# Embedding gather, two-layer pairwise interaction network, width pooling and three-layer MLP

A Trainium2 kernel in raw Bass, and a series of changes to it. Each change is traced through the code, then its result is given.

The kernel gathers 32 embedding fields for 1024 rows and works through 64 groups of four embedding columns, each group 32 slots long. For each group SyncE spreads the transposed fields through `spare` into `repeated` and `pairs`, VectorE multiplies them, and TensorE contracts five blocks into `maps_sum`, mostly while the previous group runs. In each slot TensorE fills one of four `inner` banks; ScalarE or VectorE, chosen by `OWNER`, evacuates it scaled by a field, and GpSimd folds the banks that ScalarE leaves in `scaled` into `fold4`. VectorE adds the ReLU of both layers into `pooled0_wide` and `pooled1_wide`, folds them over width, and TensorE and ScalarE run the top MLP. The engines are ordered against each other by counting semaphores, with `wait_ge` counts mostly computed from the group index `G` and the slot `k`.

## The inputs

The reference program's inputs, by name, type and shape:

~~~text
dense_ctx: float32 [1024, 16]
ids: int32 [1024, 32]
tbl_0: float32 [1000, 32]
tbl_1: float32 [125000, 32]
tbl_2: float32 [125000, 32]
tbl_3: float32 [12500, 32]
tbl_4: float32 [1000, 32]
tbl_5: float32 [125000, 32]
tbl_6: float32 [125000, 32]
tbl_7: float32 [1250, 32]
tbl_8: float32 [125000, 32]
tbl_9: float32 [1000, 32]
tbl_10: float32 [125000, 32]
tbl_11: float32 [125000, 32]
tbl_12: float32 [1250, 32]
tbl_13: float32 [1000, 32]
tbl_14: float32 [12500, 32]
tbl_15: float32 [1000, 32]
tbl_16: float32 [1250, 32]
tbl_17: float32 [12500, 32]
tbl_18: float32 [1250, 32]
tbl_19: float32 [1250, 32]
tbl_20: float32 [1250, 32]
tbl_21: float32 [12500, 32]
tbl_22: float32 [1000, 32]
tbl_23: float32 [1250, 32]
tbl_24: float32 [1000, 32]
tbl_25: float32 [1000, 32]
tbl_26: float32 [1000, 32]
tbl_27: float32 [12500, 32]
tbl_28: float32 [1250, 32]
tbl_29: float32 [1250, 32]
tbl_30: float32 [1250, 32]
tbl_31: float32 [12500, 32]
W_top1: float32 [272, 512]
b_top1: float32 [512]
W_top2: float32 [512, 256]
b_top2: float32 [256]
W_top3: float32 [256, 1]
L0_rec_filter_0: float32 [1, 1024, 128]
L0_rec_filter_1: float32 [1, 4096, 128]
~~~

## The kernel

This version passes the check below.

~~~python
import concourse.bass as bass
from concourse import mybir
from contextlib import ExitStack
BATCH, FIELDS, WIDTH, MAPS = 1024, 32, 32, 128
DENSE, HID1, HID2 = 16, 512, 256
P = 128
BATCH_TILES = BATCH // P
TILES = 4
GROUPS_OF_BT = WIDTH // TILES
GROUPS = BATCH_TILES * GROUPS_OF_BT
COLS = TILES * P
DIST = P // FIELDS
BLOCKS = 5
FULL = BLOCKS - 1
SPLIT_BLOCKS = 2
UNIT_H = COLS // MAPS
FILLS = FIELDS // UNIT_H
SLOTS = TILES * FILLS
RING = 4
OWNER = "XVSSVSVS"
DVE_UNITS = OWNER.count("V") * UNIT_H
ACT_BANKS = FILLS - OWNER.count("V")
FOLD_BANKS = OWNER.count("S")
CONTRACT_AT = [5, 9, 14, 19, 25]
TURN_AT = 10
BLOCK_HIGH_AFTER = [0, 5]
FIELDS_AFTER, LAST_HIGH_AFTER, MAPS_AFTER = 7, 21, 26
EARLY_AFTER, TURNED_AFTER = 8, 13
PAIRS_AFTER = [30, 1, 6, 12, 17]
BLOCK_LOW_AFTER = [1, 6]
LAST_LOW_AFTER, SPLIT_AFTER, POOL_MAPS_AFTER = 22, 28, 30
LANES_AFTER, LANES_SUM_AFTER, TOTAL_AFTER, POOL_TOTAL_AFTER = 4, 9, 14, 20
def slots_of(owners, end):
    if end < 0:
        return slots_of(owners, end + SLOTS) - slots_of(owners, SLOTS)
    return sum(OWNER[k % FILLS] in owners for k in range(end))
def positive(count):
    return not isinstance(count, int) or count > 0
def dlrm_tower(nc, dense, ids, tables, w_top1, b_top1, w_top2, b_top2, w_top3, filter0, filter1, out):
    fp32, fp32r, int32 = mybir.dt.float32, mybir.dt.float32r, mybir.dt.int32
    ALU, ACT, AX = mybir.AluOpType, mybir.ActivationFunctionType, mybir.AxisListType
    with ExitStack() as ctx:
        def sb(name, shape, dt=fp32):
            return ctx.enter_context(nc.sbuf_tensor(name, shape, dt))
        def pb(name, dt=fp32):
            return ctx.enter_context(nc.psum_tensor(name, [P, COLS], dt))
        def sem(name):
            return ctx.enter_context(nc.semaphore(name))
        identity = sb("identity", [P, P])
        field_match = sb("field_match", [P, FIELDS])
        pair_filter = sb("pair_filter", [P, FULL - SPLIT_BLOCKS, MAPS])
        split_high = sb("split_high", [P, SPLIT_BLOCKS, MAPS], fp32r)
        split_low = sb("split_low", [P, SPLIT_BLOCKS, MAPS], fp32r)
        last_high = sb("last_high", [P, MAPS], fp32r)
        last_filter = sb("last_filter", [P, MAPS], fp32r)
        takes_high = sb("takes_high", [P, 1])
        takes_low = sb("takes_low", [P, 1])
        filter1_full = sb("filter1_full", [P, FIELDS * MAPS])
        filter1_high = sb("filter1_high", [P, FIELDS * MAPS], fp32r)
        filter1_low = sb("filter1_low", [P, FIELDS * MAPS], fp32r)
        top1 = sb("top1", [P, 3, HID1])
        top2 = sb("top2", [P, HID1 // P, HID2])
        top3 = sb("top3", [P, HID2 // P])
        bias1 = sb("bias1", [P, HID1 // P])
        bias2 = sb("bias2", [P, HID2 // P])
        ids_all = sb("ids_all", [P, BATCH_TILES, FIELDS], int32)
        ids_now = sb("ids_now", [P, FIELDS], int32)
        gathered = sb("gathered", [P, FIELDS, WIDTH])
        embedded = sb("embedded", [P, FIELDS, BATCH_TILES * WIDTH])
        fields = sb("fields", [P, 2, TILES, FIELDS])
        early = sb("early", [P, FIELDS, TILES])
        early_t = sb("early_t", [P, P])
        repeated = sb("repeated", [P, COLS])
        pairs = sb("pairs", [P, BLOCKS, COLS])
        block_high = sb("block_high", [P, COLS], fp32r)
        block_low = sb("block_low", [P, COLS], fp32r)
        last_pairs = sb("last_pairs", [P, COLS], fp32r)
        maps_high = sb("maps_high", [P, 2, COLS], fp32r)
        maps_low = sb("maps_low", [P, 2, COLS], fp32r)
        pooled0 = gathered[:, :, :].rearrange("p f d -> p (f d)")
        lanes = sb("lanes", [P, 2, UNIT_H, COLS])
        lanes_half = sb("lanes_half", [P, 2 * COLS])
        lanes_sum = sb("lanes_sum", [P, COLS])
        scaled = sb("scaled", [P, 2, FOLD_BANKS * COLS])
        setup = scaled[:, :, :].rearrange("p j c -> p (j c)")
        pair_both = setup[:, 0:BLOCKS * 2 * MAPS].rearrange("p (t a n) -> p t a n", t=BLOCKS, a=2)
        pair_sum = setup[:, BLOCKS * 2 * MAPS:BLOCKS * 3 * MAPS].rearrange("p (t n) -> p t n", t=BLOCKS)
        last_low = setup[:, BLOCKS * 3 * MAPS:(BLOCKS * 3 + 1) * MAPS]
        extra = sb("extra", [P, 2, COLS])
        fold1 = sb("fold1", [P, 1024])
        fold2 = sb("fold2", [P, 512])
        fold3 = sb("fold3", [P, 256])
        fold4 = sb("fold4", [P, 2, COLS])
        total = sb("total", [P, COLS])
        pooled0_wide = sb("pooled0_wide", [P, BATCH_TILES * COLS])
        pooled1_wide = filter1_full
        pooled1 = sb("pooled1", [P, BATCH])
        dense_in = sb("dense_in", [P, BATCH_TILES, P])
        in_order = embedded[:, :, :].rearrange("p f c -> p (f c)")
        hidden1 = in_order[:, 0:HID1 // P * BATCH].rearrange("p (k b) -> p k b", b=BATCH)
        hidden2 = in_order[:, HID1 // P * BATCH:(HID1 + HID2) // P * BATCH].rearrange(
            "p (k b) -> p k b", b=BATCH)
        rest = in_order[:, (HID1 + HID2) // P * BATCH:]
        pooled1_t, dense_t = rest[:, 0:BATCH], rest[:, BATCH:2 * BATCH]
        y_row = pooled1[0:1, :]
        inner = [pb(f"inner{i}") for i in range(RING)]
        turned = [pb(f"turned{i}") for i in range(2)]
        maps_sum = [pb(f"maps_sum{i}") for i in range(2)]
        ids_loaded = sem("ids_loaded")
        filter0_loaded = sem("filter0_loaded")
        filter1_loaded = sem("filter1_loaded")
        top_loaded = sem("top_loaded")
        rows_gathered = sem("rows_gathered")
        embedded_ready = sem("embedded_ready")
        stored = sem("stored")
        identity_blank = sem("identity_blank")
        identity_ready = sem("identity_ready")
        match_ready = sem("match_ready")
        blanks_ready = sem("blanks_ready")
        pair_filter_ready = sem("pair_filter_ready")
        high_ready = sem("high_ready")
        low_ready = sem("low_ready")
        ids_ready = sem("ids_ready")
        fields_ready = sem("fields_ready")
        early_ready = sem("early_ready")
        fields_turned = sem("fields_turned")
        turned_copied = sem("turned_copied")
        turned_stored = sem("turned_stored")
        repeated_loaded = sem("repeated_loaded")
        moved_loaded = [sem(f"moved_loaded{t}") for t in range(BLOCKS)]
        pairs_ready = sem("pairs_ready")
        block_high_ready = sem("block_high_ready")
        block_low_ready = sem("block_low_ready")
        last_high_ready = sem("last_high_ready")
        last_low_ready = sem("last_low_ready")
        last_filter_steps = sem("last_filter_steps")
        block_contracted = sem("block_contracted")
        maps_high_ready = sem("maps_high_ready")
        maps_low_ready = sem("maps_low_ready")
        pooled0_added = sem("pooled0_added")
        inner_ready = sem("inner_ready")
        unit_added = sem("unit_added")
        bank_scaled = sem("bank_scaled")
        folded = sem("folded")
        lanes_halved = sem("lanes_halved")
        lanes_summed = sem("lanes_summed")
        pooled_folded = sem("pooled_folded")
        total_ready = sem("total_ready")
        pooled1_added = sem("pooled1_added")
        top_turned = sem("top_turned")
        top_turned_copied = sem("top_turned_copied")
        hidden_summed = sem("hidden_summed")
        hidden_ready = sem("hidden_ready")
        y_summed = sem("y_summed")
        y_ready = sem("y_ready")
        def load_pairs(queue):
            def load(block_, first, count, row, apart):
                src = bass.AP(tensor=filter0.tensor, offset=row * MAPS,
                              ap=[[(FIELDS + 1) * MAPS, count], [apart * MAPS, 2], [1, MAPS]])
                queue.dma_start(pair_both[first:first + count, block_, :, :], src).then_inc(filter0_loaded, 16)
            half = FIELDS // 2
            diagonal = bass.AP(tensor=filter0.tensor, offset=0, ap=[[(FIELDS + 1) * MAPS, FIELDS], [1, MAPS]])
            queue.dma_start(pair_both[0:FIELDS, 0, 0, :], diagonal).then_inc(filter0_loaded, 16)
            for s in range(1, half):
                at = s % DIST * FIELDS
                load(s // DIST, at, FIELDS - s, s, (FIELDS - 1) * s)
                i = FIELDS - s
                load(s // DIST, at + i, s, (FIELDS + 1) * i + FIELDS * (s - FIELDS), (FIELDS - 1) * (FIELDS - s))
            for copy in range(4):
                load(FULL, copy * half, half, half, (FIELDS - 1) * half)
        PAIR_LOADS = 1 + 2 * (FIELDS // 2 - 1) + 4
        mlp_steps = [(half, layer, o) for half in range(2) for layer, outs in ((1, HID1), (2, HID2))
                     for o in range(outs // P)]
        spare = nc.dram_tensor("spare", (2, 2 * FIELDS, COLS), fp32, kind="Internal").ap()
        block = ctx.enter_context(nc.Block())
        @block.sync
        def _(sp):
            sp.dma_start(ids_all[:, :, :], ids.rearrange("(t p) f -> p t f", p=P)).then_inc(ids_loaded, 16)
            sp.dma_start(filter1_full[:, :].rearrange("m (h n) -> m h n", h=FIELDS),
                         filter1.rearrange("o (h m) n -> m (o h) n", m=MAPS)).then_inc(filter1_loaded, 16)
            sp.wait_ge(blanks_ready, 2)
            load_pairs(sp)
            sp.wait_ge(blanks_ready, 4)
            for k in range(2):
                sp.dma_start(top1[:, k, :], w_top1[k * P:(k + 1) * P, :]).then_inc(top_loaded, 16)
            sp.dma_start(top1[0:DENSE, 2, :], w_top1[2 * P:2 * P + DENSE, :]).then_inc(top_loaded, 16)
            sp.dma_start(top2[:, :, :], w_top2.rearrange("(k p) n -> p k n", p=P)).then_inc(top_loaded, 16)
            sp.dma_start(top3[:, :], w_top3.rearrange("(k p) n -> p (k n)", p=P),
                         allow_slow_non_contiguous=True).then_inc(top_loaded, 16)
            sp.dma_start(bias1[:, :], b_top1.rearrange("(k p) -> p k", p=P),
                         allow_slow_non_contiguous=True).then_inc(top_loaded, 16)
            sp.dma_start(bias2[:, :], b_top2.rearrange("(k p) -> p k", p=P),
                         allow_slow_non_contiguous=True).then_inc(top_loaded, 16)
            sp.dma_start(dense_in[:, :, 0:DENSE],
                         dense.rearrange("(t p) f -> p t f", p=P)).then_inc(top_loaded, 16)
            def spread_group(G, par):
                base = spare[par, 0, 0:1]
                def rows(first, step, count):
                    return bass.AP(tensor=base.tensor, offset=base.offset + first * COLS,
                                   ap=[[step * COLS, count], [COLS, FIELDS], [1, COLS]])
                def write(copy):
                    sp.dma_start(spare[par, copy * FIELDS:(copy + 1) * FIELDS, :].rearrange(
                        "f (j s) -> (f j) s", s=P), early_t[:, :]).then_inc(turned_stored, 16)
                sp.wait_ge(turned_copied, G + 1)
                write(0)
                if positive(G):
                    sp.wait_ge(block_contracted, (G - 1) * BLOCKS + 1)
                write(1)
                sp.wait_ge(turned_stored, (G + 1) * 32)
                for t in range(FULL):
                    if t and positive(G):
                        sp.wait_ge(block_contracted, (G - 1) * BLOCKS + (t + 1))
                    sp.dma_start(pairs[:, t, :], rows(DIST * t, 1, DIST)).then_inc(moved_loaded[t], 16)
                if positive(G):
                    sp.wait_ge(pairs_ready, G * BLOCKS)
                sp.dma_start(repeated[:, :], rows(0, 0, DIST)).then_inc(repeated_loaded, 16)
                if positive(G):
                    sp.wait_ge(last_low_ready, G)
                sp.dma_start(pairs[0:2 * FIELDS, FULL, :], rows(DIST * FULL, 0, 2)).then_inc(moved_loaded[FULL], 16)
            def batch_tile(bt, more):
                for g in range(GROUPS_OF_BT):
                    spread_group(bt * GROUPS_OF_BT + g, g % 2)
            batch_tile(0, True)
            with sp.Fori(1, BATCH_TILES) as bt:
                sp.wait_ge(rows_gathered, (bt + 1) * (16 * FIELDS))
                sp.dma_start(embedded[:, :, bass.ds(bt * WIDTH, WIDTH)],
                             gathered[:, :, :]).then_inc(embedded_ready, 16)
                batch_tile(bt, True)
            sp.wait_ge(y_ready, 2)
            sp.dma_start(out.rearrange("b o -> o b"), y_row[0:1, :]).then_inc(stored, 16)
            sp.wait_ge(stored, 16)
        @block.gpsimd
        def _(pool):
            nc.gpsimd.memset(identity[:, :], 1.0).then_inc(identity_blank, 1)
            pool.wait_ge(identity_blank, 1)
            nc.gpsimd.affine_select(out=identity[:, :], in_=identity[:, :], compare_op=ALU.is_equal,
                                    fill=0.0, base=0, pattern=[[-1, P]],
                                    channel_multiplier=1).then_inc(identity_ready, 1)
            def next_ids(bt):
                pool.wait_ge(ids_ready, bt) if positive(bt) else None
                nc.gpsimd.tensor_copy(ids_now[:, :], ids_all[:, bass.ds(bt, 1), :].rearrange(
                    "p t f -> p (t f)")).then_inc(ids_ready, 1)
                pool.wait_ge(ids_ready, bt + 1)
            def gather(f, landing):
                pool.indirect_dma_start(landing[:, f, 0:WIDTH], None, tables[f][:, :],
                                        bass.IndirectOffsetOnAxis(ap=ids_now[:, f:f + 1], axis=0)
                                        ).then_inc(rows_gathered, 16)
            def fold_tile(group, j, par):
                tile = group * TILES + j
                pool.wait_ge(bank_scaled, group * (TILES * ACT_BANKS) + (j + 1) * ACT_BANKS)
                if positive(tile):
                    pool.wait_ge(folded, tile * 4)
                nc.gpsimd.tensor_tensor(fold1[:, :], scaled[:, j % 2, 0:1024], scaled[:, j % 2, 1024:2048],
                                        ALU.add).then_inc(folded, 1)
                pool.wait_ge(folded, tile * 4 + 1)
                nc.gpsimd.tensor_tensor(fold2[:, :], fold1[:, 0:512], fold1[:, 512:1024],
                                        ALU.add).then_inc(folded, 1)
                pool.wait_ge(folded, tile * 4 + 2)
                nc.gpsimd.tensor_tensor(fold3[:, :], fold2[:, 0:256], fold2[:, 256:512],
                                        ALU.add).then_inc(folded, 1)
                pool.wait_ge(folded, tile * 4 + 3)
                if positive(group - 1):
                    pool.wait_ge(total_ready, group - 1)
                nc.gpsimd.tensor_tensor(fold4[:, par, j * MAPS:(j + 1) * MAPS], fold3[:, 0:MAPS],
                                        fold3[:, MAPS:2 * MAPS], ALU.add).then_inc(folded, 1)
            def batch_tile(bt, more):
                if more:
                    pool.wait_ge(rows_gathered, (bt + 1) * (16 * FIELDS))
                    if positive(bt):
                        pool.wait_ge(embedded_ready, bt * 16)
                    next_ids(bt + 1)
                for g in range(GROUPS_OF_BT):
                    for j in range(TILES):
                        fold_tile(bt * GROUPS_OF_BT + g, j, g % 2)
                        n = g * TILES + j
                        for f in range(3 * n // 2, 3 * (n + 1) // 2):
                            if more and f < FIELDS:
                                gather(f, gathered)
            pool.wait_ge(ids_loaded, 16)
            next_ids(0)
            for f in range(FIELDS):
                gather(f, embedded)
            batch_tile(0, True)
            with pool.Fori(1, BATCH_TILES - 1) as bt:
                batch_tile(bt, True)
            batch_tile(BATCH_TILES - 1, False)
        @block.scalar
        def _(act):
            act.wait_ge(filter1_loaded, 16)
            nc.scalar.activation(filter1_high[:, :], filter1_full[:, :], ACT.Copy).then_inc(high_ready, 1)
            act.wait_ge(pair_filter_ready, 1)
            nc.scalar.activation(split_high[:, :, :], pair_sum[:, 0:SPLIT_BLOCKS, :],
                                 ACT.Copy).then_inc(high_ready, 1)
            nc.scalar.activation(last_high[:, :], pair_sum[:, FULL, :], ACT.Copy).then_inc(high_ready, 1)
            def rows_of(G):
                return embedded[:, :, bass.ds(G * TILES, TILES)].rearrange("p f j -> p j f")
            def fields_can_be_taken(G):
                if positive(G // GROUPS_OF_BT):
                    act.wait_ge(embedded_ready, G // GROUPS_OF_BT * 16)
                if positive(G - 1):
                    act.wait_ge(unit_added, (G - 1) * (TILES * DVE_UNITS))
                    act.wait_ge(bank_scaled, (G - 1) * (TILES * ACT_BANKS))
            def take_fields(G, par):
                nc.scalar.activation(fields[:, par, :, :], rows_of(G), ACT.Copy).then_inc(fields_ready, 1)
            def early_can_be_taken(G):
                if positive(G // GROUPS_OF_BT):
                    act.wait_ge(embedded_ready, G // GROUPS_OF_BT * 16)
                if positive(G):
                    act.wait_ge(fields_turned, G)
            def take_early(G):
                nc.scalar.activation(early[:, :, :], embedded[:, :, bass.ds(G * TILES, TILES)],
                                     ACT.Copy).then_inc(early_ready, 1)
            def take_block_high(G, t):
                act.wait_ge(pairs_ready, G * BLOCKS + (t + 1))
                if positive(G * BLOCKS + t):
                    used = G * BLOCKS + t if t else (G - 1) * BLOCKS + SPLIT_BLOCKS
                    act.wait_ge(block_contracted, used)
                nc.scalar.activation(block_high[:, :], pairs[:, t, :], ACT.Copy).then_inc(block_high_ready, 1)
            def take_last_high(G):
                act.wait_ge(pairs_ready, (G + 1) * BLOCKS)
                if positive(G):
                    act.wait_ge(block_contracted, G * BLOCKS)
                nc.scalar.activation(last_pairs[0:2 * FIELDS, :], pairs[0:2 * FIELDS, FULL, :],
                                     ACT.Copy).then_inc(last_high_ready, 1)
            def take_turned(G):
                act.wait_ge(fields_turned, G + 1)
                if positive(G):
                    act.wait_ge(turned_stored, G * 32)
                nc.scalar.activation(early_t[:, :], turned[0][:, 0:P], ACT.Copy).then_inc(turned_copied, 1)
            def take_maps(G, par):
                act.wait_ge(block_contracted, (G + 1) * BLOCKS)
                if positive(G - 1):
                    act.wait_ge(inner_ready, (G - 1) * SLOTS)
                nc.scalar.activation(maps_high[:, par, :], maps_sum[par][:, :],
                                     ACT.Relu).then_inc(maps_high_ready, 1)
            def group(G, par, more1, more2):
                for k in range(SLOTS):
                    j, b = k // FILLS, k % FILLS
                    if OWNER[b] == "V":
                        continue
                    if b == 0 and positive(G * TILES + (j - 1)):
                        act.wait_ge(folded, G * (TILES * 4) + ((j - 2) * 4 + 1))
                        act.wait_ge(unit_added, G * (TILES * DVE_UNITS) + ((j - 2) * DVE_UNITS + UNIT_H))
                    if more1 and k == FIELDS_AFTER:
                        fields_can_be_taken(G + 1)
                    if more2 and k == EARLY_AFTER:
                        early_can_be_taken(G + 2)
                    act.wait_ge(inner_ready, G * SLOTS + (k + 1))
                    for c in range(UNIT_H):
                        h = b * UNIT_H + c
                        if OWNER[b] == "X":
                            dst = extra[:, j % 2, c * MAPS:(c + 1) * MAPS]
                        else:
                            at = OWNER[:b].count("S") * COLS + c * MAPS
                            dst = scaled[:, j % 2, at:at + MAPS]
                        last = nc.scalar.activation(dst, inner[k % RING][:, c * MAPS:(c + 1) * MAPS],
                                                    ACT.Copy, scale=fields[:, par, j, h:h + 1])
                    last.then_inc(bank_scaled, 1)
                    if more1 and k == FIELDS_AFTER:
                        take_fields(G + 1, 1 - par)
                    if more1 and k == LAST_HIGH_AFTER:
                        take_last_high(G + 1)
                    if more1 and k == MAPS_AFTER:
                        take_maps(G + 1, 1 - par)
                    if more1 and k in BLOCK_HIGH_AFTER:
                        take_block_high(G + 1, BLOCK_HIGH_AFTER.index(k))
                    if more2 and k == EARLY_AFTER:
                        take_early(G + 2)
                    if more2 and k == TURNED_AFTER:
                        take_turned(G + 2)
            act.wait_ge(rows_gathered, 16 * FIELDS)
            take_early(0)
            take_fields(0, 0)
            take_turned(0)
            early_can_be_taken(1)
            take_early(1)
            take_turned(1)
            for t in range(SPLIT_BLOCKS):
                take_block_high(0, t)
            take_last_high(0)
            take_maps(0, 0)
            group(0, 0, True, True)
            group(1, 1, True, True)
            with act.Fori(1, GROUPS // 2 - 1) as pair:
                group(pair * 2, 0, True, True)
                group(pair * 2 + 1, 1, True, True)
            group(GROUPS - 2, 0, True, False)
            group(GROUPS - 1, 1, False, False)
            act.wait_ge(top_loaded, 16 * 8)
            for n, (half, layer, o) in enumerate(mlp_steps):
                act.wait_ge(hidden_summed, n + 1)
                dst, bias = (hidden1, bias1) if layer == 1 else (hidden2, bias2)
                nc.scalar.activation(dst[:, o, half * 512:(half + 1) * 512], inner[n % RING][:, :],
                                     ACT.Relu, bias=bias[:, o:o + 1]).then_inc(hidden_ready, 1)
            for half in range(2):
                act.wait_ge(y_summed, half + 1)
                nc.scalar.activation(y_row[0:1, half * 512:(half + 1) * 512], turned[half][0:1, :],
                                     ACT.Copy).then_inc(y_ready, 1)
        @block.vector
        def _(dve):
            nc.vector.memset(pair_both[:, 0, 1, :], 0.0).then_inc(blanks_ready, 1)
            nc.vector.memset(pair_both[:, FULL, :, :], 0.0).then_inc(blanks_ready, 1)
            dve.wait_ge(identity_ready, 1)
            nc.vector.tensor_reduce(field_match[:, :], identity[:, :].rearrange("p (q f) -> p f q", f=FIELDS),
                                    AX.X, ALU.add).then_inc(match_ready, 1)
            dve.wait_ge(match_ready, 1)
            nc.vector.tensor_reduce(takes_high[:, :], field_match[:, 0:FIELDS // 2], AX.X,
                                    ALU.add).then_inc(last_filter_steps, 1)
            nc.vector.tensor_reduce(takes_low[:, :], field_match[:, FIELDS // 2:FIELDS], AX.X,
                                    ALU.add).then_inc(last_filter_steps, 1)
            nc.vector.memset(dense_in[:, :, :], 0.0).then_inc(blanks_ready, 1)
            nc.vector.memset(top1[:, 2, :], 0.0).then_inc(blanks_ready, 1)
            nc.vector.memset(last_pairs[2 * FIELDS:P, :].bitcast(fp32), 0.0).then_inc(last_filter_steps, 1)
            nc.vector.memset(pooled0_wide[:, :], 0.0).then_inc(pooled0_added, 1)
            dve.wait_ge(high_ready, 1)
            nc.vector.tensor_tensor(filter1_low[:, :], filter1_full[:, :],
                                    filter1_high[:, :].bitcast(fp32), ALU.subtract).then_inc(low_ready, 1)
            dve.wait_ge(low_ready, 1)
            nc.vector.memset(pooled1_wide[:, :], 0.0).then_inc(pooled1_added, 1)
            dve.wait_ge(filter0_loaded, 16 * PAIR_LOADS)
            nc.vector.tensor_tensor(pair_sum[:, :, :], pair_both[:, :, 0, :], pair_both[:, :, 1, :],
                                    ALU.add).then_inc(pair_filter_ready, 1)
            if SPLIT_BLOCKS < FULL:
                kept = pair_both[:, SPLIT_BLOCKS:FULL, :, :]
                nc.vector.tensor_tensor(pair_filter[:, :, :], kept[:, :, 0, :], kept[:, :, 1, :],
                                        ALU.add).then_inc(pair_filter_ready, 1)
            dve.wait_ge(high_ready, 2)
            dve.wait_ge(pair_filter_ready, 1)
            nc.vector.tensor_tensor(split_low[:, :, :], pair_sum[:, 0:SPLIT_BLOCKS, :],
                                    split_high[:, :, :].bitcast(fp32), ALU.subtract).then_inc(low_ready, 1)
            dve.wait_ge(high_ready, 3)
            nc.vector.tensor_tensor(last_low[:, :], pair_sum[:, FULL, :], last_high[:, :].bitcast(fp32),
                                    ALU.subtract).then_inc(last_filter_steps, 1)
            dve.wait_ge(last_filter_steps, 4)
            nc.vector.tensor_scalar(last_low[:, :], last_low[:, :], takes_low[:, 0:1], None,
                                    ALU.mult).then_inc(last_filter_steps, 1)
            dve.wait_ge(last_filter_steps, 5)
            nc.vector.scalar_tensor_tensor(out=last_filter[:, :], in0=last_high[:, :].bitcast(fp32),
                                           scalar=takes_high[:, 0:1], in1=last_low[:, :],
                                           op0=ALU.mult, op1=ALU.add).then_inc(last_filter_steps, 1)
            def make_pairs(G, t):
                rows = slice(0, P if t < FULL else 2 * FIELDS)
                dve.wait_ge(repeated_loaded, (G + 1) * 16)
                dve.wait_ge(moved_loaded[t], (G + 1) * 16)
                nc.vector.tensor_tensor(pairs[rows, t, :], pairs[rows, t, :], repeated[rows, :],
                                        ALU.mult).then_inc(pairs_ready, 1)
            def take_block_low(G, t):
                dve.wait_ge(block_high_ready, G * SPLIT_BLOCKS + (t + 1))
                if positive(G * BLOCKS + t):
                    used = G * BLOCKS + t if t else (G - 1) * BLOCKS + SPLIT_BLOCKS
                    dve.wait_ge(block_contracted, used)
                nc.vector.tensor_tensor(block_low[:, :], pairs[:, t, :], block_high[:, :].bitcast(fp32),
                                        ALU.subtract).then_inc(block_low_ready, 1)
            def take_last_low(G):
                dve.wait_ge(last_high_ready, G + 1)
                rows = slice(FIELDS, 2 * FIELDS)
                nc.vector.tensor_tensor(last_pairs[rows, :], pairs[rows, FULL, :],
                                        last_pairs[rows, :].bitcast(fp32), ALU.subtract).then_inc(last_low_ready, 1)
            def split_maps(G, par):
                dve.wait_ge(maps_high_ready, G + 1)
                nc.vector.scalar_tensor_tensor(out=maps_low[:, par, :], in0=maps_sum[par][:, :], scalar=0.0,
                                               in1=maps_high[:, par, :].bitcast(fp32), op0=ALU.max,
                                               op1=ALU.subtract).then_inc(maps_low_ready, 1)
            def pool_maps(G, par):
                dve.wait_ge(maps_high_ready, G + 1)
                dve.wait_ge(pooled0_added, G + 1)
                acc = pooled0_wide[:, bass.ds(G // GROUPS_OF_BT * COLS, COLS)]
                nc.vector.scalar_tensor_tensor(out=acc, in0=maps_sum[par][:, :], scalar=0.0, in1=acc,
                                               op0=ALU.max, op1=ALU.add).then_inc(pooled0_added, 1)
            def halve_lanes(G, par):
                dve.wait_ge(unit_added, (G + 1) * (TILES * DVE_UNITS))
                nc.vector.tensor_tensor(lanes_half[:, :].rearrange("p (a n) -> p a n", a=2),
                                        lanes[:, par, 0:2, :], lanes[:, par, 2:4, :],
                                        ALU.add).then_inc(lanes_halved, 1)
            def sum_lanes(G):
                dve.wait_ge(lanes_halved, G + 1)
                nc.vector.tensor_tensor(lanes_sum[:, :], lanes_half[:, 0:COLS], lanes_half[:, COLS:2 * COLS],
                                        ALU.add).then_inc(lanes_summed, 1)
            def sum_total(G, par):
                dve.wait_ge(lanes_summed, G + 1)
                dve.wait_ge(folded, (G + 1) * (TILES * 4))
                nc.vector.tensor_tensor(total[:, :], lanes_sum[:, :], fold4[:, par, :],
                                        ALU.add).then_inc(total_ready, 1)
            def pool_total(G):
                dve.wait_ge(total_ready, G + 1)
                dve.wait_ge(pooled1_added, G + 1)
                acc = pooled1_wide[:, bass.ds(G // GROUPS_OF_BT * COLS, COLS)]
                nc.vector.scalar_tensor_tensor(out=acc, in0=total[:, :], scalar=0.0, in1=acc,
                                               op0=ALU.max, op1=ALU.add).then_inc(pooled1_added, 1)
            def group(G, par, more1, more2, folds=(), fold=None):
                folds = list(folds)
                for k in range(SLOTS):
                    j, b = k // FILLS, k % FILLS
                    if OWNER[b] != "V":
                        continue
                    n_before = OWNER[:b].count("V") * UNIT_H
                    if n_before == 0:
                        dve.wait_ge(bank_scaled, G * (TILES * ACT_BANKS) + (j * ACT_BANKS + 1))
                        if positive(G - 1):
                            dve.wait_ge(lanes_halved, G - 1)
                    dve.wait_ge(inner_ready, G * SLOTS + (k + 1))
                    for c in range(UNIT_H):
                        h = b * UNIT_H + c
                        acc = lanes[:, par, c, j * MAPS:(j + 1) * MAPS]
                        before = extra[:, j % 2, c * MAPS:(c + 1) * MAPS] if n_before == 0 else acc
                        if n_before:
                            dve.wait_ge(unit_added, G * (TILES * DVE_UNITS)
                                        + (j * DVE_UNITS + n_before + c - UNIT_H + 1))
                        nc.vector.scalar_tensor_tensor(out=acc, in0=inner[k % RING][:, c * MAPS:(c + 1) * MAPS],
                                                       scalar=fields[:, par, j, h:h + 1], in1=before,
                                                       op0=ALU.mult, op1=ALU.add).then_inc(unit_added, 1)
                    if folds and k not in (LANES_AFTER, LANES_SUM_AFTER, TOTAL_AFTER, POOL_TOTAL_AFTER):
                        wide, narrow, bt = folds.pop(0)
                        fold(wide, narrow, bt, bt + 1)
                    if positive(G) and k == LANES_AFTER:
                        halve_lanes(G - 1, 1 - par)
                    if positive(G) and k == LANES_SUM_AFTER:
                        sum_lanes(G - 1)
                    if positive(G) and k == TOTAL_AFTER:
                        sum_total(G - 1, 1 - par)
                    if positive(G) and k == POOL_TOTAL_AFTER:
                        pool_total(G - 1)
                    if more1 and k in PAIRS_AFTER[1:]:
                        make_pairs(G + 1, PAIRS_AFTER.index(k))
                    if more1 and k in BLOCK_LOW_AFTER:
                        take_block_low(G + 1, BLOCK_LOW_AFTER.index(k))
                    if more1 and k == LAST_LOW_AFTER:
                        take_last_low(G + 1)
                    if more1 and k == SPLIT_AFTER:
                        split_maps(G + 1, 1 - par)
                    if more1 and k == POOL_MAPS_AFTER:
                        pool_maps(G + 1, 1 - par)
                    if more2 and k == PAIRS_AFTER[0]:
                        make_pairs(G + 2, 0)
            for t in range(BLOCKS):
                make_pairs(0, t)
                if t < SPLIT_BLOCKS:
                    take_block_low(0, t)
            take_last_low(0)
            split_maps(0, 0)
            pool_maps(0, 0)
            make_pairs(1, 0)
            group(0, 0, True, True)
            group(1, 1, True, True)
            with dve.Fori(1, GROUPS // 2 - 1) as pair:
                group(pair * 2, 0, True, True)
                group(pair * 2 + 1, 1, True, True)
            def fold_pooled(wide, narrow, first, end):
                v = wide[:, first * COLS:end * COLS].rearrange("p (t j n) -> p t n j", j=TILES, n=P)
                nc.vector.tensor_reduce(narrow[:, first * P:end * P].rearrange("p (t n) -> p t n", n=P), v,
                                        AX.X, ALU.add).then_inc(pooled_folded, 1)
            def copy_turned(half):
                for src, dst in ((0, pooled1_t), (1, dense_t)):
                    dve.wait_ge(top_turned, half * 2 + src + 1)
                    nc.vector.tensor_copy(dst[:, half * 512:(half + 1) * 512],
                                          turned[src][:, :]).then_inc(top_turned_copied, 1)
            group(GROUPS - 2, 0, True, False)
            dve.wait_ge(pooled0_added, GROUPS + 1)
            half_tiles = BATCH_TILES // 2
            group(GROUPS - 1, 1, False, False,
                  [(wide, narrow, bt) for wide, narrow in ((pooled0_wide, pooled0), (pooled1_wide, pooled1))
                   for bt in range(half_tiles)], fold_pooled)
            copy_turned(0)
            halve_lanes(GROUPS - 1, 1)
            fold_pooled(pooled0_wide, pooled0, half_tiles, BATCH_TILES)
            sum_lanes(GROUPS - 1)
            fold_pooled(pooled1_wide, pooled1, half_tiles, BATCH_TILES - 1)
            sum_total(GROUPS - 1, 1)
            pool_total(GROUPS - 1)
            dve.wait_ge(pooled1_added, GROUPS + 1)
            fold_pooled(pooled1_wide, pooled1, BATCH_TILES - 1, BATCH_TILES)
            copy_turned(1)
        @block.tensor
        def _(pe):
            def turn_fields(G):
                pe.wait_ge(early_ready, G + 1)
                if positive(G):
                    pe.wait_ge(turned_copied, G)
                nc.tensor.transpose(turned[0][:, 0:P], early[:, :, :].rearrange("p f j -> p (f j)"),
                                    identity[:, :]).then_inc(fields_turned, 1)
            def contract(G, t, par):
                if t == 0 and positive(G - 1):
                    pe.wait_ge(maps_low_ready, G - 1)
                    pe.wait_ge(pooled0_added, G)
                if t < SPLIT_BLOCKS:
                    pe.wait_ge(block_low_ready, G * SPLIT_BLOCKS + (t + 1))
                    nc.tensor.matmul(maps_sum[par][:, :], split_high[:, t, :], block_low[:, :],
                                     start=(t == 0), stop=False)
                    nc.tensor.matmul(maps_sum[par][:, :], split_low[:, t, :], block_high[:, :],
                                     start=False, stop=False)
                    last = nc.tensor.matmul(maps_sum[par][:, :], split_high[:, t, :], block_high[:, :],
                                            start=False, stop=False)
                else:
                    pe.wait_ge(pairs_ready, G * BLOCKS + (t + 1))
                    last = nc.tensor.matmul(maps_sum[par][:, :], pair_filter[:, t - SPLIT_BLOCKS, :], pairs[:, t, :],
                                            start=(t == 0), stop=False)
                last.then_inc(block_contracted, 1)
            def contract_last(G, par):
                pe.wait_ge(last_low_ready, G + 1)
                nc.tensor.matmul(maps_sum[par][:, :], last_filter[:, :], last_pairs[:, :], start=False,
                                 stop=True).then_inc(block_contracted, 1)
            def group(G, par, more1, more2):
                pe.wait_ge(maps_low_ready, G + 1)
                for k in range(SLOTS):
                    j, b = k // FILLS, k % FILLS
                    if more1 and k in CONTRACT_AT[:FULL]:
                        contract(G + 1, CONTRACT_AT.index(k), 1 - par)
                    if more1 and k == CONTRACT_AT[FULL]:
                        contract_last(G + 1, 1 - par)
                    if more2 and k == TURN_AT:
                        turn_fields(G + 2)
                    if positive(G * SLOTS + (k - RING + 1)):
                        if OWNER[(k - RING) % FILLS] == "V":
                            pe.wait_ge(unit_added, G * (TILES * DVE_UNITS)
                                       + slots_of("V", k - RING + 1) * UNIT_H)
                        else:
                            pe.wait_ge(bank_scaled, G * (TILES * ACT_BANKS) + slots_of("SX", k - RING + 1))
                    high = maps_high[:, par, j * P:(j + 1) * P]
                    low = maps_low[:, par, j * P:(j + 1) * P]
                    cols = slice(b * COLS, (b + 1) * COLS)
                    y = inner[k % RING]
                    nc.tensor.matmul(y[:, :], low, filter1_high[:, cols], start=True, stop=False)
                    nc.tensor.matmul(y[:, :], high, filter1_low[:, cols], start=False, stop=False)
                    nc.tensor.matmul(y[:, :], high, filter1_high[:, cols], start=False,
                                     stop=True).then_inc(inner_ready, 1)
            pe.wait_ge(identity_ready, 1)
            turn_fields(0)
            turn_fields(1)
            pe.wait_ge(pair_filter_ready, 2)
            pe.wait_ge(low_ready, 2)
            for t in range(FULL):
                contract(0, t, 0)
            pe.wait_ge(last_filter_steps, 6)
            contract_last(0, 0)
            group(0, 0, True, True)
            group(1, 1, True, True)
            with pe.Fori(1, GROUPS // 2 - 1) as pair:
                group(pair * 2, 0, True, True)
                group(pair * 2 + 1, 1, True, True)
            group(GROUPS - 2, 0, True, False)
            group(GROUPS - 1, 1, False, False)
            pe.wait_ge(top_loaded, 16 * 8)
            pe.wait_ge(unit_added, GROUPS * TILES * DVE_UNITS)
            pe.wait_ge(bank_scaled, GROUPS * TILES * ACT_BANKS)
            for half in range(2):
                pe.wait_ge(pooled_folded, 8 + 3 * half)
                if half:
                    pe.wait_ge(top_turned_copied, 2)
                for src in range(2):
                    for j in range(TILES):
                        bt = half * TILES + j
                        a = pooled1[:, bt * P:(bt + 1) * P] if src == 0 else dense_in[:, bt, :]
                        last = nc.tensor.transpose(turned[src][:, j * P:(j + 1) * P], a, identity[:, :])
                    last.then_inc(top_turned, 1)
                pe.wait_ge(top_turned_copied, 2 * (half + 1))
                cols = slice(half * 512, (half + 1) * 512)
                for n, (of_half, layer, o) in enumerate(mlp_steps):
                    if of_half != half:
                        continue
                    if n >= RING:
                        pe.wait_ge(hidden_ready, n - RING + 1)
                    if layer == 1:
                        terms = [(top1[:, k, o * P:(o + 1) * P], rhs[:, cols])
                                 for k, rhs in enumerate((pooled0, pooled1_t, dense_t))]
                    else:
                        pe.wait_ge(hidden_ready, n - o)
                        terms = [(top2[:, k, o * P:(o + 1) * P], hidden1[:, k, cols]) for k in range(HID1 // P)]
                    for k, (w, x) in enumerate(terms):
                        last = nc.tensor.matmul(inner[n % RING][:, :], w, x, start=(k == 0),
                                                stop=(k == len(terms) - 1))
                    last.then_inc(hidden_summed, 1)
            for half in range(2):
                pe.wait_ge(hidden_ready, len(mlp_steps) // 2 * (half + 1))
                for k in range(HID2 // P):
                    last = nc.tensor.matmul(turned[half][0:1, :], top3[:, k:k + 1],
                                            hidden2[:, k, half * 512:(half + 1) * 512],
                                            start=(k == 0), stop=(k == HID2 // P - 1))
                last.then_inc(y_summed, 1)
_INS = (["dense_ctx", "ids"] + [f"tbl_{f}" for f in range(FIELDS)]
        + ["W_top1", "b_top1", "W_top2", "b_top2", "W_top3", "L0_rec_filter_0", "L0_rec_filter_1"])
def kernel(**inputs):
    import numpy as _np
    import concourse.bacc as _bacc
    from concourse import mybir as _mybir
    from concourse.bass_utils import run_bass_kernel_spmd as _run
    nc = _bacc.Bacc("TRN2", target_bir_lowering=False, num_devices=1)
    arrays, ap = {}, {}
    for name in _INS:
        a = _np.ascontiguousarray(inputs[name])
        arrays[f"in_{name}"] = a
        ap[name] = nc.dram_tensor(f"in_{name}", a.shape, _mybir.dt.from_np(a.dtype), kind="ExternalInput").ap()
    out = nc.dram_tensor("out_y", (BATCH, 1), _mybir.dt.float32, kind="ExternalOutput").ap()
    dlrm_tower(nc, ap["dense_ctx"], ap["ids"], [ap[f"tbl_{f}"] for f in range(FIELDS)], ap["W_top1"],
               ap["b_top1"], ap["W_top2"], ap["b_top2"], ap["W_top3"], ap["L0_rec_filter_0"],
               ap["L0_rec_filter_1"], out)
    r = _run(nc, [arrays], core_ids=[0])
    return r.results[0]["out_y"]
~~~

## The check

Each version is built for the chip and then run in the instruction-level simulator with its race detector on. The run must end, and the outputs must be finite and agree with the reference within bounds. A version can fail by a data race (a PSUM bank conflict among them), a semaphore race, a deadlock, NaN or inf, wrong values, a read of memory that it has not written, or a refusal by the build. The simulator fills memory that was never written with NaN and refuses most reads of bytes that still belong to an earlier tile.

## Change 1, to the kernel above

~~~diff
--- before.py
+++ after.py
@@ -21,15 +21,15 @@
 DVE_UNITS = OWNER.count("V") * UNIT_H
 ACT_BANKS = FILLS - OWNER.count("V")
 FOLD_BANKS = OWNER.count("S")
-CONTRACT_AT = [5, 9, 14, 19, 25]
+CONTRACT_AT = [7, 11, 15, 20, 25]
 TURN_AT = 10
-BLOCK_HIGH_AFTER = [0, 5]
+BLOCK_HIGH_AFTER = [0, 7]
 FIELDS_AFTER, LAST_HIGH_AFTER, MAPS_AFTER = 7, 21, 26
 EARLY_AFTER, TURNED_AFTER = 8, 13
-PAIRS_AFTER = [30, 1, 6, 12, 17]
-BLOCK_LOW_AFTER = [1, 6]
-LAST_LOW_AFTER, SPLIT_AFTER, POOL_MAPS_AFTER = 22, 28, 30
-LANES_AFTER, LANES_SUM_AFTER, TOTAL_AFTER, POOL_TOTAL_AFTER = 4, 9, 14, 20
+PAIRS_AFTER = [30, 1, 12, 17, 20]
+BLOCK_LOW_AFTER = [4, 9]
+LAST_LOW_AFTER, SPLIT_AFTER, POOL_MAPS_AFTER = 22, 28, 12
+LANES_AFTER, LANES_SUM_AFTER, TOTAL_AFTER, POOL_TOTAL_AFTER = 6, 14, 20, 25
 def slots_of(owners, end):
     if end < 0:
         return slots_of(owners, end + SLOTS) - slots_of(owners, SLOTS)
@@ -528,8 +528,8 @@
                         take_last_low(G + 1)
                     if more1 and k == SPLIT_AFTER:
                         split_maps(G + 1, 1 - par)
-                    if more1 and k == POOL_MAPS_AFTER:
-                        pool_maps(G + 1, 1 - par)
+                    if k == POOL_MAPS_AFTER:
+                        pool_maps(G, par)
                     if more2 and k == PAIRS_AFTER[0]:
                         make_pairs(G + 2, 0)
             for t in range(BLOCKS):
@@ -538,7 +538,6 @@
                     take_block_low(0, t)
             take_last_low(0)
             split_maps(0, 0)
-            pool_maps(0, 0)
             make_pairs(1, 0)
             group(0, 0, True, True)
             group(1, 1, True, True)
@@ -555,7 +554,7 @@
                     nc.vector.tensor_copy(dst[:, half * 512:(half + 1) * 512],
                                           turned[src][:, :]).then_inc(top_turned_copied, 1)
             group(GROUPS - 2, 0, True, False)
-            dve.wait_ge(pooled0_added, GROUPS + 1)
+            dve.wait_ge(pooled0_added, GROUPS)
             half_tiles = BATCH_TILES // 2
             group(GROUPS - 1, 1, False, False,
                   [(wide, narrow, bt) for wide, narrow in ((pooled0_wide, pooled0), (pooled1_wide, pooled1))
~~~

The change moves `pool_maps(G, par)` into group G at slot 12, drops the call before the first group, lowers the wait on `pooled0_added` to `GROUPS`, and shifts other slot positions. Two things are to be checked: whether the last `pool_maps` write to `pooled0_wide` completes before the `fold_pooled` that reads it, and whether the new slot positions leave no cycle of waits between the engines.

`pool_maps(63, 1)` is issued at slot 12 of the last group and writes batch tile 7's columns of `pooled0_wide`. The wait for `GROUPS` is met by the memset and 63 calls, 1 + 63 = 64, and the eight folds inside that group read tiles 0 to 3. After it, `halve_lanes` waits for `unit_added` at 64 * 48 = 3072. The last of those units belongs to slot 30, behind `pool_maps(63, 1)` on VectorE's strict FIFO queue, so the write is complete before tiles 4 to 7 are folded.

Inside a group the waits run ScalarE 0, VectorE 4, TensorE 7 for block 0; then ScalarE 7, VectorE 9, TensorE 11. `make_pairs` at 12 and 17 feeds `contract` at 15 and 20. VectorE 20, ScalarE 21, VectorE 22, TensorE 25, ScalarE 26 and VectorE 28 finish the next maps. Every slot belongs to the engine that uses it, and every arrow points forward. `contract(G, 0)` waits for `pooled0_added` at G, the count after `pool_maps(G - 2)` in an earlier group. SyncE's loads for the group after next wait for nothing later than VectorE 22, ahead of `make_pairs` at 30. No circle closes.

Verdict: it passes the check.

Result: the version passed the check.

## Change 2, to the kernel above

This one passes the check and is taken as given; a later change starts from it.

~~~diff
--- before.py
+++ after.py
@@ -52,6 +52,7 @@
         split_high = sb("split_high", [P, SPLIT_BLOCKS, MAPS], fp32r)
         split_low = sb("split_low", [P, SPLIT_BLOCKS, MAPS], fp32r)
         last_high = sb("last_high", [P, MAPS], fp32r)
+        last_low = sb("last_low", [P, MAPS])
         last_filter = sb("last_filter", [P, MAPS], fp32r)
         takes_high = sb("takes_high", [P, 1])
         takes_low = sb("takes_low", [P, 1])
@@ -198,27 +199,29 @@
                 def rows(first, step, count):
                     return bass.AP(tensor=base.tensor, offset=base.offset + first * COLS,
                                    ap=[[step * COLS, count], [COLS, FIELDS], [1, COLS]])
-                def write(copy):
+                sp.wait_ge(turned_copied, G + 1)
+                if positive(G - 1):
+                    sp.wait_ge(repeated_loaded, (G - 1) * 16)
+                    for t in range(BLOCKS):
+                        sp.wait_ge(moved_loaded[t], (G - 1) * 16)
+                for copy in range(2):
                     sp.dma_start(spare[par, copy * FIELDS:(copy + 1) * FIELDS, :].rearrange(
                         "f (j s) -> (f j) s", s=P), early_t[:, :]).then_inc(turned_stored, 16)
-                sp.wait_ge(turned_copied, G + 1)
-                write(0)
-                if positive(G):
-                    sp.wait_ge(block_contracted, (G - 1) * BLOCKS + 1)
-                write(1)
                 sp.wait_ge(turned_stored, (G + 1) * 32)
-                for t in range(FULL):
-                    if t and positive(G):
-                        sp.wait_ge(block_contracted, (G - 1) * BLOCKS + (t + 1))
-                    sp.dma_start(pairs[:, t, :], rows(DIST * t, 1, DIST)).then_inc(moved_loaded[t], 16)
                 if positive(G):
                     sp.wait_ge(pairs_ready, G * BLOCKS)
                 sp.dma_start(repeated[:, :], rows(0, 0, DIST)).then_inc(repeated_loaded, 16)
+                for t in range(FULL):
+                    if positive(G):
+                        sp.wait_ge(block_contracted, (G - 1) * BLOCKS + (t + 1))
+                    sp.dma_start(pairs[:, t, :], rows(DIST * t, 1, DIST)).then_inc(moved_loaded[t], 16)
                 if positive(G):
                     sp.wait_ge(last_low_ready, G)
                 sp.dma_start(pairs[0:2 * FIELDS, FULL, :], rows(DIST * FULL, 0, 2)).then_inc(moved_loaded[FULL], 16)
             def batch_tile(bt, more):
                 for g in range(GROUPS_OF_BT):
+                    if more and g == 2:
+                        pass
                     spread_group(bt * GROUPS_OF_BT + g, g % 2)
             batch_tile(0, True)
             with sp.Fori(1, BATCH_TILES) as bt:
~~~

## Change 3, on top of change 2

~~~diff
--- before.py
+++ after.py
@@ -48,11 +48,10 @@
             return ctx.enter_context(nc.semaphore(name))
         identity = sb("identity", [P, P])
         field_match = sb("field_match", [P, FIELDS])
-        pair_filter = sb("pair_filter", [P, FULL - SPLIT_BLOCKS, MAPS])
+        pair_filter = sb("pair_filter", [P, BLOCKS, MAPS])
         split_high = sb("split_high", [P, SPLIT_BLOCKS, MAPS], fp32r)
         split_low = sb("split_low", [P, SPLIT_BLOCKS, MAPS], fp32r)
         last_high = sb("last_high", [P, MAPS], fp32r)
-        last_low = sb("last_low", [P, MAPS])
         last_filter = sb("last_filter", [P, MAPS], fp32r)
         takes_high = sb("takes_high", [P, 1])
         takes_low = sb("takes_low", [P, 1])
~~~

The change enlarges `pair_filter` to `BLOCKS` blocks and removes the separate `last_low` tensor. Two things are to be checked: whether the `tensor_tensor` that writes `pair_filter[:, :, :]` has an output shape matching its `kept` inputs, and whether every use of `last_low` refers to the later slice of `setup` rather than to the removed tensor.

The `tensor_tensor` for the kept blocks writes `pair_filter[:, :, :]`, now [128, 5, 128], from `kept` slices of [128, 2, 128]: 640 output elements a partition against 256 per input. That is a fault, but the line sits in the vector block, which is traced only after all tensors are allocated.

Every use of `last_low` comes after `last_low = setup[:, BLOCKS * 3 * MAPS:(BLOCKS * 3 + 1) * MAPS]`, which already rebound the name. The removed tensor had no reader, so this place holds.

The bytes decide. The change gives back 512 a partition and adds 3 * 128 * 4 = 1,536. The three `filter1` tensors, `embedded`, `lanes`, `scaled` and `pooled0_wide` take 131,072; the other tensors up to `pooled1` now take 78,120, together 209,192. The Trainium skill (SBUF — State Buffer) puts about 208 KiB, 212,992 bytes, at a kernel's disposal on a partition. At most 3,800 remain, and `dense_in` asks for 8 * 128 * 4 = 4,096. Its allocation cannot be met, and building stops there.

Verdict: the build refuses it.

Result: the version was refused by the build.

~~~text
AssertionError: ran out of SBUF while allocating tensor dense_in (dt.float32[128, 8, 128]); need 4096B, have 3520B (base=225824, top=229344)
  line 695, in kernel: dlrm_tower(nc, ap["dense_ctx"], ap["ids"], [ap[f"tbl_{f}"] for f in range(FIELDS)], ap["W_top1"],
  line 98, in dlrm_tower: dense_in = sb("dense_in", [P, BATCH_TILES, P])
  line 44, in sb: return ctx.enter_context(nc.sbuf_tensor(name, shape, dt))
~~~

## Change 4, to the kernel above

~~~diff
--- before.py
+++ after.py
@@ -528,8 +528,8 @@
                         take_last_low(G + 1)
                     if more1 and k == SPLIT_AFTER:
                         split_maps(G + 1, 1 - par)
-                    if more1 and k == POOL_MAPS_AFTER:
-                        pool_maps(G + 1, 1 - par)
+                    if k == POOL_MAPS_AFTER:
+                        pool_maps(G, par)
                     if more2 and k == PAIRS_AFTER[0]:
                         make_pairs(G + 2, 0)
             for t in range(BLOCKS):
@@ -538,7 +538,6 @@
                     take_block_low(0, t)
             take_last_low(0)
             split_maps(0, 0)
-            pool_maps(0, 0)
             make_pairs(1, 0)
             group(0, 0, True, True)
             group(1, 1, True, True)
@@ -555,13 +554,14 @@
                     nc.vector.tensor_copy(dst[:, half * 512:(half + 1) * 512],
                                           turned[src][:, :]).then_inc(top_turned_copied, 1)
             group(GROUPS - 2, 0, True, False)
-            dve.wait_ge(pooled0_added, GROUPS + 1)
+            dve.wait_ge(pooled0_added, GROUPS)
             half_tiles = BATCH_TILES // 2
             group(GROUPS - 1, 1, False, False,
                   [(wide, narrow, bt) for wide, narrow in ((pooled0_wide, pooled0), (pooled1_wide, pooled1))
                    for bt in range(half_tiles)], fold_pooled)
             copy_turned(0)
             halve_lanes(GROUPS - 1, 1)
+            dve.wait_ge(pooled0_added, GROUPS + 1)
             fold_pooled(pooled0_wide, pooled0, half_tiles, BATCH_TILES)
             sum_lanes(GROUPS - 1)
             fold_pooled(pooled1_wide, pooled1, half_tiles, BATCH_TILES - 1)
~~~

The change pools each group's own maps at slot 30, drops `pool_maps(0, 0)`, lowers the wait before the last group to `GROUPS`, and adds a `GROUPS + 1` wait before the second-half `fold_pooled`. Two things are to be checked: whether `contract` overwrites `maps_sum[par]` only after `pool_maps` has read it, and whether `pooled0_added` reaches each awaited count from instructions issued before the wait.

`contract(G, 0)` starts a new sum in `maps_sum[par]`, last used by group G-2, and first waits for `maps_low_ready` at G-1 and `pooled0_added` at G. The memset gives 1 and groups 0 to G-2 give G-1 more, so G is reached exactly when `pool_maps(G - 2)` has finished reading. That call sits at slot 30 of group G-2, and `contract(G, 0)` runs at TensorE's slot 5 of group G-1. `take_maps(G - 2)` fed it from group G-3, or from before group 0, so its read depends on nothing behind the overwrite.

For the counts, `pool_maps(G)` waits for G + 1, which the memset and the G earlier calls supply; group 0 needs only the memset. Before the last group the memset and 63 calls make 64 = `GROUPS`, covering tiles 0 to 3 folded there. Slot 30 belongs to VectorE, since `OWNER[6]` is "V", and the call is free of `more1`, so group 63 makes the 64th. The wait for 65 follows it in the queue and is met. It also orders the tile 7 write, the last one, before the second-half fold.

Verdict: it passes the check.

Result: the version passed the check.
